# A change to a kernel

A Trainium2 kernel in raw Bass. Each change is traced through the code before it is run; then its result is given, and at the end why.

## The inputs

From the reference program:

~~~python
kernel_name = 'mk_xattn_ffn_d1_seqx_r2_444e0b'
~~~

The reference program's inputs, by name, type and shape:

~~~text
x: float32 [4, 2048, 512]
ctx_512: float32 [4, 77, 256]
L0_xattn_Wq: float32 [512, 512]
L0_xattn_bq: float32 [512]
L0_xattn_Wk: float32 [256, 512]
L0_xattn_bk: float32 [512]
L0_xattn_Wv: float32 [256, 512]
L0_xattn_bv: float32 [512]
L0_xattn_Wo: float32 [512, 512]
L0_xattn_bo: float32 [512]
L0_ffn_gate_w: float32 [8, 512]
L0_ffn_expert_w: float32 [8, 512, 512]
~~~

## The kernel

This version passes the check below. Parts that the changes do not touch are left out, as marked.

~~~python
import math
from contextlib import ExitStack
import concourse.bass as bass
from concourse import mybir
F32, F32R, F16, BF16, I32 = (mybir.dt.float32, mybir.dt.float32r, mybir.dt.float16,
                             mybir.dt.bfloat16, mybir.dt.int32)
ALU = mybir.AluOpType
ACT = mybir.ActivationFunctionType
X = mybir.AxisListType.X
P = 128
B, LQ, DM = 4, 2048, 512
LK, DC = 77, 256
H = 16
DK = DM // H
E = 8
EPS = 1e-5
KT = DM // P
CT = DC // P
HG = P // DK
TPC = 4
CH = TPC * P
NCHUNK = B * LQ // CH
CPB = NCHUNK // B
P_DVE = 2
KR = 3 * DK + 1
VR = 96
VC = DK + 1
NTOK = B * LQ
REGION = NTOK + P
ROW = DM + 3
C_RSTD, C_NMR, C_ID = DM, DM + 1, DM + 2
NTILE = NTOK // P + E
UNROLL = 8
NAHEAD = 2
SCALE = 1.0 / float(DK) ** 0.5
TOP = 16384.0
TOP_QK = 2048.0
ROW_ONE = 16384.0
ZEROS_MADE = 4
def order(text):
    names = [(w.rstrip("0123456789"), w) for w in text.split()]
    return [(kind, *(int(d) for d in w[len(kind):])) for kind, w in names]
STEPS = order("""
    T0 T1 NM C0 T2 C1 T3 O0 C2 S00 S01 Q0 S02 S03 O1 S10 M00 C3 S11 M01 Q1 S12 PV0 S13 M02 GC M03 M10 S20 S21 M11 M12
    O2 M13 S22 S23 Q2 R S30 S31 PV1 M20 Q3 S32 M21 S33 M22 PV2 M23 O3 M30 GX PV3 M31 M32 M33
""")
VECTOR = order("""
    T0 T1 NM C0 T2 C1 K T3 O0 B0 P00 P01 C2 Q0 O1 M00 B1 L0 C3 M01 L1 P10 P11 L2 Q1 M02 GC M03 L3 M10 M11 H P20 LE P21
    M12 V00 V01 O2 M13 B2 Q2 R V10 V11 M20 SL P30 Q3 V20 M21 M22 M23 V21 P31 O3 M30 B3 GX VE V30 M31 M32 M33 V31
""")
SCALAR = order("""
    T0 T1 C0 T2 C1 T3 S00 S01 C2 Q0 S02 S03 C3 S10 S11 Q1 S12 S13 EX0 S20 S21 S22 S23 Q2 X0 S30 S31 Q3 S32 X1 X2 S33 X3
""")
GPSIMD = order("""
    A0 A1 A2 P02 P03 A3 P12 P13 F P22 P23 P32 P33 G D
""")
STEPS_FIRST = order("""
    CX0 CX1 K0 K1 K2 K3 T0 AT T1 T2 AB CG DV0 T3 DV1 Q0 BT M00 M01 Q1 M02 DV2 M03 M10 M11 BB Q2 Q3 M12 M13 M20 DV3 M21
# ... lines 59 to 71 stand in the diff
""")
STEPS_ZERO = order("""
    GY NM DW0 T0 T1 T2 T3 S00 S01 DW1 DW2 S02 DW3 S03 Q0 S10 S11 M00 PV0 M01 S12 M02 Q1 S13 S20 DT M03 S21 M10 PV1 S22
    M11 M12 S23 Q2 M13 DG S30 S31 Q3 M20 M21 DB S32 M22 S33 M23 PV2 M30 DK M31 GX M32 M33 PV3
""")
VECTOR_ZERO = order("""
    GY NM DV2 DW0 DV3 T0 T1 WO0 T2 T3 P00 P01 DW1 DW2 CV L0 DW3 Q0 WO1 M00 P10 L1 V00 M01 M02 Q1 P11 V01 L2 P20 DT M03
    M10 P21 M11 V10 L3 M12 WO2 LE Q2 M13 DG P30 P31 Q3 M20 M21 V11 WO3 DB M22 M23 V20 M30 DK V21 M31 GX M32 M33 V30
    V31 GB
""")
SCALAR_ZERO = order("""
    DV3 WO1 T0 T1 T2 T3 S00 S01 S02 S03 Q0 S10 WO2 S11 S12 Q1 S13 S20 S21 S22 WO3 S23 Q2 S30 DG S31 Q3 EX2 X0 S32 S33
    X1 X2 EX3 X3
""")
GPSIMD_ZERO = order("""
    P02 P03 P12 P13 P22 F P23 P32 P33 TR A0 A1 A2 A3
""")
STEPS_LAST = order("""
    NM C0 C1 C2 C3 O0 S00 S01 O1 S02 GC S03 S10 O2 R S11 S12 O3 S13 E00 E01 PV0 S20 S21 S22 E02 S23 PV1 E03 S30 E10
    E11 S31 S32 S33 PV2 PV3
""")
VECTOR_LAST = order("""
    NM C0 C1 C2 C3 O0 B0 O1 P00 GC H P01 P10 O2 B1 R B2 O3 P11 V00 E00 SL E01 P20 V01 E02 P21 B3 V10 E03 VE P30 P31
    V11 V20 V21 E10 V30 V31 E11
""")
SCALAR_LAST = order("""
    C0 C1 C2 C3 S00 S01 S02 S03 S10 S11 S12 S13 E00 E01 S20 S21 E02 S22 S23 E03 S30 S31 S32 S33 E10 E11
""")
STEPS_END = order("""
    E12 C0 C1 C2 C3 E13 E20 E21 GC O0 R E22 E23 O1 E30 E31 O2 E32 O3 E33 E40 E41 E42 E43 E50 TT E51 E52 E53 E60 E61
    E62 E63 E70 E71 E72 E73
""")
VECTOR_END = order("""
    E12 C0 C1 C2 C3 E13 E20 E21 GC H O0 R PD TA E22 E23 B0 O1 E30 B1 VF0 E31 SL O2 E32 O3 B2 B3 E33 VF1 E40 E41 E42
    E43 E50 TT E51 E52 E53 E60 E61 E62 E63 E70 E71 E72 E73
""")
SCALAR_END = order("""
    E12 C0 C1 C2 C3 E13 E20 E21 E22 E23 E30 E31 E32 E33 E40 E41 E42 E43 E50 E51 E52 E53 E60 E61 E62 E63 E70 E71 E72
    E73
""")
FRONT, CORE, TAIL = {"T", "Q", "M", "GX"}, {"NM", "S", "PV", "P", "V", "K", "A"}, {"C", "O", "GC", "R", "B", "H", "VE", "SL", "G", "D"}
NEXT = {"X", "L", "LE", "F"}
SUMS = {"EX"}
BANKED = {"T", "C", "NM", "Q", "M", "O", "GX", "GC", "R", "E", "DW", "DT", "DG", "DB", "DK", "GY", "TT"}
SPLIT = {"T", "C", "Q", "E", "DG"}
WB, SB = 4, 2
LOADED = CPB * (B - 1)
def steps_of(front, core, tail, new=False, table=STEPS, sums=False):
    return [s for s in table if (s[0] in FRONT and front) or (s[0] in CORE and core) or (s[0] in TAIL and tail)
            or (s[0] in NEXT and new) or (s[0] in SUMS and sums)]
assert VECTOR.index(("GC",)) < VECTOR.index(("GX",))
assert STEPS[-1] == ("M", KT - 1, TPC - 1)
for _pe, _dve, _act in ((STEPS, VECTOR, SCALAR), (STEPS_FIRST, VECTOR_FIRST, SCALAR_FIRST),
                        (STEPS_ZERO, VECTOR_ZERO, SCALAR_ZERO), (STEPS_LAST, VECTOR_LAST, SCALAR_LAST), (STEPS_END, VECTOR_END, SCALAR_END)):
    for _kinds, _table in ((BANKED, _dve), (SPLIT, _act)):
        assert [s for s in _pe if s[0] in _kinds] == [s for s in _table if s[0] in _kinds]
STARTS = {id(STEPS): (STEPS_FIRST, STEPS_ZERO), id(VECTOR): (VECTOR_FIRST, VECTOR_ZERO),
          id(SCALAR): (SCALAR_FIRST, SCALAR_ZERO), id(GPSIMD): (GPSIMD_FIRST, GPSIMD_ZERO)}
ENDINGS = {id(STEPS): (STEPS_LAST, STEPS_END), id(VECTOR): (VECTOR_LAST, VECTOR_END),
           id(SCALAR): (SCALAR_LAST, SCALAR_END)}
class Chunk:
    def __init__(self, b, c):
        self.b, self.c = b, c
    def plus(self, k):
        return Chunk(self.b, self.c + k)
    @property
    def static(self):
        return isinstance(self.b, int)
    @property
# ... lines 141 to 160 left out
    def number(self, what, kinds):
        own = [s for s in self.steps() if s[0] in kinds]
        first, second, full = (len([s for s in t if s[0] in kinds])
# ... lines 164 to 167 left out
        if self.is_(0):
            return first + k
        if self.is_(NCHUNK):
            before = len([s for s in STEPS_LAST if s[0] in kinds])
            return first + second + full * (NCHUNK - 2) + before + k
        return (self.n - 1) * full + (first + second + k)
def build(nc, x, ctx, Wq, bq, Wk, bk, Wv, bv, Wo, bo, gate_w, expert_w, out):
# ... lines 175 to 178 left out
    def sem(name):
        if name not in sems:
            sems[name] = es.enter_context(nc.semaphore(name))
        return sems[name]
# ... lines 183 to 247 left out
    place = {"q_st": 0, "spare": 16384, "pp": 32768, "pf": 49152, "cc": 57344, "cT": 65536, "nmT": 73728, "xt3": 75776,
# ... lines 249 to 281 left out
    def load_keys(eng, b, dst, name, parts=range(3)):
        for part in parts:
            half = part // 2
            for j in range(HG):
                src = k_nat[half][j * DK:(j + 1) * DK, :, bass.ds(b, 1), :].rearrange("p g a s -> p (g a) s")
                eng.dma_start(dst[part * DK:(part + 1) * DK, j:H:HG, :], src).then_inc(sem(name), 16)
    def build_k(tt, b):
        for j in range(HG):
            src = k_nat[0][j * DK:(j + 1) * DK, :, bass.ds(b, 1), :].rearrange("p g a s -> p (g a) s")
            ins = tt.tensor_copy(k_cur[j * DK:(j + 1) * DK, :, j * LK:(j + 1) * LK], src)
        ins.then_inc(sem("k_built"), 1)
    def stack_k(tt, b):
        wait_alone(tt, "keys_in", 16 * 3 * HG * b)
        tt.tensor_copy(k_now[0:3 * DK, :, :], k_next[0:3 * DK, :, :]).then_inc(sem("stack_built"), 1)
    def copy_v(b):
        for dst, src in zip(v_now, v_all):
            ins = nc.vector.tensor_copy(dst[:], src[:, bass.ds(b, 1), :, :].rearrange("p a h k -> p (a h) k"))
        ins.then_inc(sem("v_built"), 1)
    row = at("row", [P, UNROLL, ROW], F32, "cc")
    tab = at("tab", [P, 2, NTILE], I32, "q_st", 16384 - 576)
    def first_row(sp, t):
        return sp.value_load(tab[0:1, 0, bass.ds(t, 1)], min_val=0, max_val=E * REGION)
    def load_rows(sp, first, u):
        sp.dma_start(row[:, u, :], rows[bass.ds(first, P), :]).then_inc(sem(f"row_in{u}"), 16)
    with ExitStack() as st:
        q_st = at("q_st", [P, H, CH], F16, "q_st")
        nmT = at("nmT", [H, CH], F16, "nmT")
        pf = at("pf", [LK, HG, CH], F32, "pf")
        pp = [at(f"p_{s}", [VR, 2, HG, CH], F16, "pp", n * 8192) for n, s in enumerate(("hi", "lo"))]
        cc = at("cc", [P, TPC, DM], F32, "cc")
        cT = [at(f"cT_{s}", [P, KT, CH], F16, "cT", n * 4096) for n, s in enumerate(("hi", "lo"))]
        used_up = [0]
        def late(name, shape, dt=F32):
            size = 4 * math.prod(shape[1:])
            used_up[0] += -(-size // 32) * 32
            assert used_up[0] <= 16384 - 576
            return at(name, shape, dt, "q_st", used_up[0] - -(-size // 32) * 32)
        zrow = late("zrow", [P, ROW])
        row_p = late("row_p", [P, 1])
        region = late("region", [P, E])
        ntf = late("ntf", [P, E])
        nti = late("nti", [P, E], I32)
        sums = [late(f"sums{n}", [P, 4 + E]) for n in range(4)]
        jump = late("jump", [P, E])
        start = late("start", [P, 1])
        pair = late("pair", [P, 2, E])
        cols = late("cols", [P, 2])
        pads = late("pads", [P, E], I32)
        sbank = [st.enter_context(nc.psum_tensor(f"scoresT{c}", [P, 512], F32)) for c in range(SB)]
        obank = [st.enter_context(nc.psum_tensor(f"pv{c}", [P, 512], F32)) for c in range(2)]
        wbank = [st.enter_context(nc.psum_tensor(f"work{c}", [P, 512], F32)) for c in range(WB)]
        blk = st.enter_context(nc.Block())
        def spare(name, shape, dt, where):
            return at(name, shape, dt, "spare", where)
        raw_q = at("raw_q", [P, KT, DM], F32, "cc")
        raw_o = at("raw_o", [P, KT, DM], F32, "xt3")
        woT = at("woT", [P, KT, DM], F32, "cT")
        cx = at("cx", [LK, B, DC], F32, "pf")
        raw_k = at("raw_k", [P, CT, DM], F32, "pf", 4096)
        kf = at("kf", [P, KT, B, LK], F32, "q_st")
        raw_v = spare("raw_v", [P, CT, DM], F32, 0)
        cxT = spare("cxT", [P, CT, B, LK], F32, 4096)
        bmat = spare("bmat", [P, 2, KT, P], F32, 6592)
        wgT = spare("wgT", [E, DM], F32, 10688)
        gT = spare("gT", [P, KT, E], F32, 12736)
        wgf = spare("wgf", [P, KT, E], F32, 12864)
        g8 = spare("g8", [E, DM], F32, 12992)
        onesf = spare("onesf", [P, P], F32, 15040)
        gmean = spare("gmean", [E, 1], F32, 15552)
        bvec = spare("bvec", [P, 4, KT], F32, 15584)
# ... lines 352 to 358 stand in the diff
        diag_a = spare("diag_a", [2, 2], BF16, 15840)
        diag_b = spare("diag_b", [4, 4], BF16, 15872)
        bound = spare("bound", [P, 6], F32, 15904)
        zero = spare("zero", [P, 1], F32, 15936)
        ebuf = [slot_at(f"ebuf_{n}", [P, 2, DM], F32, 5 + n, SLOT // 2) for n in range(2)]
        scale_bank = sbank[1]
        v_bank = [obank[1], obank[0], sbank[0], sbank[1]]
        v_order = [0, 1, 2, 3]
        pieces = expert_w.rearrange("e (t p) h -> (e t) p h", p=P)
        def sum_number(i, k):
            return k if i.before_loop else i.n + 3
        def sum_par(i, k):
            return k % 2 if i.before_loop else (i.slot + 1) % 2
        def piece(p):
            return pieces[bass.ds(2 * p, 2), :, :].rearrange("a p h -> p a h")
        full = steps_of(True, True, True)
        assert len([st_ for st_ in full if st_[0] in BANKED]) % WB == 0
        def use(i, *what):
            return i.number(what, BANKED)
        def bank_of(i, *what):
            return wbank[i.number(what, BANKED) % WB]
        def iterations(eng, iteration):
            iteration(Chunk(0, -1))
            iteration(Chunk(0, 0))
            for n in range(1, NCHUNK + 1):
                iteration(Chunk((n - 1) // CPB, (n - 1) % CPB + 1))
        def has_ln(i):
            return i.n + 2 < NCHUNK
        class OwnCount:
            def __init__(self, per):
                self.per, self.before, self.done, self.base = per, 0, 0, 0
            def begin(self, i):
                self.before += self.done
                self.base = self.before
                self.done = 0
            def value(self):
                return self.base + self.done
        def p_lo(tt, eng, i, g, j):
            wait_alone(eng, "exp_done", H * i.n + g * HG + j + 1 + SB)
            return tt.tensor_tensor(pp[1][0:LK, g % 2, j, :], pf[:, j, :], pp[0][0:LK, g % 2, j, :], ALU.subtract)
        @blk.sync
        def _(sp):
            def load(dst, src, name):
                sp.dma_start(dst, src).then_inc(sem(name), 16)
            def prologue():
                load(cx[:], ctx.rearrange("b s d -> s b d"), "ld_cx")
                load(raw_k[:], Wk.rearrange("(t p) n -> p t n", p=P), "ld_wk")
                for t in range(TPC):
                    load(xt[0][:, t, :], x[0, t * P:(t + 1) * P, :], "x_in0" if t == TPC - 1 else f"x_first{t}")
                for k in range(KT):
                    load(raw_q[:, k, :], Wq[k * P:(k + 1) * P, :], f"ld_wq{k}")
                load(raw_v[:], Wv.rearrange("(t p) n -> p t n", p=P), "ld_wv")
                load(raw_o[:], Wo.rearrange("(t p) n -> p t n", p=P), "ld_wo")
                load(xt[1][:], xv[1], "x_in1")
                load(bo_rep[:], bo.rearrange("(a n) -> a n", a=1).to_broadcast([P, DM]), "ld_bo_rep")
                with nc.allow_non_contiguous_dma(reason="two bias vectors by feature"):
                    load(bvec[:, BV, :], bv.rearrange("(t p) -> p t", p=P), "ld_bias")
                    load(bvec[:, BO, :], bo.rearrange("(t p) -> p t", p=P), "ld_bias")
                load(xt[2][:], xv[2], "x_in2")
                for k in range(2):
                    load(ebuf[k][:], piece(k), f"e_pre{k}")
                load(er_pre[:], expert_w[E - 1].rearrange("(t p) h -> p t h", p=P), f"e_in{E - 1}")
            def stack_queries(i, g):
                if i.is_(-1) and g >= 2:
                    return
                if g % 2 and not i.is_(-1):
                    wait_alone(sp, "scores_ready", H * i.n + (g + 1) * HG)
                if g % 2 or i.n < 1 or i.n > LOADED:
                    sp.wait_ge(sem("work_used"), use(i, "Q", g) + 1)
                if g % 2:
                    stack_pair(g // 2)
            def stack_pair(pair):
                for part, half in ((0, 0), (1, 1), (2, 0)):
                    for j in range(HG):
                        sp.dma_start(
                            q_st[part * DK:(part + 1) * DK, 2 * pair * HG + j:2 * (pair + 1) * HG:HG, :],
# ... lines 435 to 488 left out
        def _(pool):
# ... lines 490 to 608 left out
            for half in range(2):
                two = slice(2 * half, 2 * half + 2)
# ... lines 611 to 621 left out
        def _(pe):
# ... lines 623 to 627 left out
            def value_heads(b):
                if b == 0:
                    pe.wait_ge(sem("ld_wv"), 16)
                if b == 1:
                    pe.wait_ge(sem("gT_ready"), 1)
# ... lines 633 to 636 left out
            def context(k):
# ... lines 638 to 648 left out
                ins.then_inc(sem("g_filled"), 1)
            def keys(g):
# ... lines 651 to 656 left out
            def scale_step(kind):
# ... lines 658 to 665 left out
                if kind == "BT":
                    pe.wait_ge(sem("mb_ready"), 1)
                    pe.wait_ge(sem("scale_a"), 1)
                    nc.tensor.transpose(scale_bank[0:4, 0:P], mb[:], ident[:]).then_inc(sem("b_turned"), 1)
# ... lines 670 to 673 left out
            first = {"CX": context, "CG": gate, "K": keys, "DV": value_heads}
            def product(dst, a, bm, first=True, final=True):
                for n, (ia, ib) in enumerate(HL):
                    ins = nc.tensor.matmul(dst, a[ia], bm[ib], start=first and n == 0, stop=final and n == 2)
# ... lines 678 to 716 left out
            def banked(i, kind, *at):
# ... lines 718 to 769 left out
                if kind == "DW":
                    k, = at
                    for f in range(KT):
                        ins = nc.tensor.transpose(ps[:, f * P:(f + 1) * P], raw_o[:, f, k * P:(k + 1) * P], ident[:])
                    return ins
                if kind == "DT":
                    used(i, "DW", KT - 1)
                    return sum_of(ps[0:E, :], [(gT[:, k, :], woT[:, k, :]) for k in range(KT)])
# ... lines 778 to 782 left out
                if kind == "DB":
                    pe.wait_ge(sem("bmat_ready"), 1)
                    return sum_of(ps[:, :], [(bmat[:, 1, k, :], raw_o[:, k, :]) for k in range(KT)])
# ... lines 786 to 795 left out
                    return ins
                if kind == "TT":
                    pe.wait_ge(sem("columns_ready"), 1)
                    for n in range(2):
                        ins = nc.tensor.transpose(ps[0:1, n * P:(n + 1) * P], cols[:, n:n + 1], ident[:])
                    return ins
                pe.wait_ge(sem("one_hot"), i.n)
                for t in range(TPC):
                    for s_ in range(t + 1):
                        nc.tensor.matmul(ps[:, t * E:(t + 1) * E], tri[:] if s_ == t else ones[:], oh[:, s_, :],
                                         start=s_ == 0, stop=s_ == t)
                for s_ in range(TPC):
                    ins = nc.tensor.matmul(ps[:, TPC * E:(TPC + 1) * E], ones[:], oh[:, s_, :],
                                           start=s_ == 0, stop=s_ == TPC - 1)
                if i.is_(NCHUNK - 3):
                    pe.wait_ge(sem("e_maxed"), 1)
                    ins = nc.tensor.transpose(ps[0:1, P:2 * P], mx_e[:], ident[:])
                if i.is_(NCHUNK - 2):
                    pe.wait_ge(sem("e_max"), 1)
                    ins = nc.tensor.matmul(ps[:, P:P + 1], ones[0:1, :], mx_2[:], start=True, stop=True)
                return ins
            def iteration(i):
                for kind, *at in i.steps():
                    if kind == "S":
                        scores(i, *at)
                    elif kind == "PV":
                        values(i, *at)
                    elif kind in first:
                        first[kind](*at)
                    elif kind in ("AT", "AB", "BT", "BB"):
                        scale_step(kind)
                    else:
                        banked(i, kind, *at).then_inc(sem("work_filled"), 1)
            iterations(pe, iteration)
        @blk.scalar
        def _(act):
            def prologue():
                with nc.allow_non_contiguous_dma(reason="two bias vectors by feature"):
                    act.dma_start(bvec[:, BK, :], bk.rearrange("(t p) -> p t", p=P)).then_inc(sem("ld_bk"), 16)
                    act.dma_start(bvec[:, BQ, :], bq.rearrange("(t p) -> p t", p=P)).then_inc(sem("ld_bq"), 16)
                act.dma_start(g8[:], gate_w).then_inc(sem("ld_gate"), 16)
            def clear(n):
                act.wait_ge(sem("zero_ready"), 1)
                flat = pp[n][:].rearrange("p a j s -> p (a j s)").bitcast(F32)
                nc.scalar.activation(flat, zero[0:VR, :].to_broadcast([VR, HG * CH]), ACT.Copy)
            def context():
                act.wait_ge(sem("cx_filled"), 1)
                nc.scalar.activation(cxT[:, 0, :, :], sbank[0][:, 0:B * LK].rearrange("p (b s) -> p b s", b=B), ACT.Copy)\
                    .then_inc(sem("cxT0"), 1)
            def keys(g):
                if g == 0:
                    act.wait_ge(sem("ld_bk"), 16)
                act.wait_ge(sem("k_filled"), g + 1)
                nc.scalar.activation(kf[:, g, :, :], wbank[g][:, 0:B * LK].rearrange("p (b s) -> p b s", b=B),
                                     ACT.Identity, bias=bvec[:, BK, g:g + 1]).then_inc(sem("k_drained"), 1)
            def first_rows(t):
                normalised_x(Chunk(0, 0), t)
            def scaled(dst, src, col):
                return nc.scalar.activation(dst, src, ACT.Identity, scale=scl[0:src.shape[0], col:col + 1])
            def query_weight(g):
                act.wait_ge(sem("scale_a"), 1)
                scaled(wq[0][:, :, g * P:(g + 1) * P], raw_q[:, :, g * P:(g + 1) * P], S_WQ).then_inc(sem("wq_hi"), 1)
            def key_hi():
                act.wait_ge(sem("scale_a"), 1)
                act.wait_ge(sem("k_nat_clear"), 1)
                scaled(k_nat[0][:, :, 0:B, :], kf[:], S_K).then_inc(sem("k_hi"), 1)
            def value_hi(b):
                act.wait_ge(sem("scale_b"), 1)
                act.wait_ge(sem("v_clear"), 1)
# ... lines 865 to 870 stand in the diff
            def bias_columns():
                act.wait_ge(sem("ld_bias"), 2 * 16)
                nc.scalar.activation(bmat[:], bvec[:, BO:BV + 1, :].unsqueeze(3).to_broadcast([P, 2, KT, P]),
                                     ACT.Copy).then_inc(sem("bmat_ready"), 1)
            act.nop().then_inc(sem("exp_done"), SB)
            def normalised_x(n, t):
                if t == 0:
                    act.wait_ge(sem("factors_ready"), n.n + 1)
                nc.scalar.activation(xn[:, t, :], xt[n.slot][:, t, :], ACT.Identity, scale=rstd[:, t:t + 1],
                                     bias=nmr[:, t:t + 1]).then_inc(sem("xn_ready"), 1)
            def sum_piece(i, k):
                par = sum_par(i, k)
                src = ebuf[par][:]
                if i.before_loop and k >= 2:
                    act.wait_ge(sem(f"e_in{E - 1}"), 16)
                    src = er_pre[:, 2 * par:2 * par + 2, :]
                else:
                    loads = 1 if i.before_loop else i.b * (CPB // 2) + (i.c + 1) // 2 + 1
                    act.wait_ge(sem(f"e_pre{par}"), 16 * loads)
                if not i.before_loop or k >= 2:
# ... lines 891 to 897 stand in the diff
                        first[kind](*at)
                    elif kind == "EX":
                        sum_piece(i, *at)
                    elif kind == "X":
                        act.wait_ge(sem("work_filled"), use(i, "T", *at) + 1)
                        normalised_x(i.plus(2), *at)
                    elif kind in SPLIT:
                        act.wait_ge(sem("work_filled"), use(i, kind, *at) + 1)
                        ps = bank_of(i, kind, *at)
                        if kind == "E":
                            e, k = at
                            if (e, k) == (0, 0):
                                act.wait_ge(sem("e_scale"), 1)
                                act.wait_ge(sem("work_used"), use(Chunk(B - 1, CPB - 1), "O", TPC - 1) + 1)
                            ins = nc.scalar.activation(e_w[:, e, 0, k, :], ps[:, :], ACT.Identity,
                                                       scale=scl[:, S_E:S_E + 1])
                        elif kind == "DG":
                            flat = ps[:, 0:KT * E]
                            nc.scalar.activation(wgf[:].rearrange("p k e -> p (k e)"), flat, ACT.Copy)
                            ins = scaled(wg[0][:].rearrange("p k e -> p (k e)"), flat, S_WG)
                        elif kind == "Q":
                            ins = nc.scalar.activation(q[0][:, at[0], :], ps[:, :], ACT.Identity,
                                                       bias=bq_s[:, at[0]:at[0] + 1])
                        else:
                            dst = (xnT if kind == "T" else cT)[0][:, :, at[0] * P:(at[0] + 1) * P]
                            ins = nc.scalar.activation(dst, ps[:, :].rearrange("p (k n) -> p k n", k=KT), ACT.Copy)
                        ins.then_inc(sem("hi_ready"), 1)
                    elif kind == "S":
                        g, j = at
                        G = KT * i.n + g
                        if j == 0:
                            act.wait_ge(sem("values_ready"), 2 * G + 2)
                        if j < P_DVE:
                            act.wait_ge(sem("p_lo_ready"), P_DVE * (G - 1) + j + 1 + HG)
                        else:
                            act.wait_ge(sem("p_lo_pool"), (HG - P_DVE) * (G - 1) + j - P_DVE + 1 + HG)
                        n = g * HG + j
                        act.wait_ge(sem("scores_ready"), H * i.n + n + 1)
                        nc.scalar.activation(pf[:, j, :], sbank[n % SB][0:LK, :], ACT.Exp, scale=exp_scale[0:LK, :])
                        nc.scalar.activation(pp[0][0:LK, g % 2, j, :], sbank[n % SB][0:LK, :], ACT.Exp,
                                             scale=exp_scale[0:LK, :]).then_inc(sem("exp_done"), 1)
            prologue()
            iterations(act, iteration)
        @blk.vector
        def _(dve):
            own = OwnCount(21)
            def mark(ins):
                own.done += 1
                ins.then_inc(sem("dve_step"), 1)
            def do(ins):
                mark(ins)
                dve.wait_ge(sem("dve_step"), own.value())
            dve.nop().then_inc(sem("stack_built"), 1)
            dve.nop().then_inc(sem("normalised"), 2)
            dve.nop().then_inc(sem("values_ready"), 4)
            dve.nop().then_inc(sem("pay_stats"), 1)
            dve.nop().then_inc(sem("p_lo_ready"), HG)
            dve.nop().then_inc(sem("p_lo_pool"), HG)
            def ln_stats(n, t):
                if t == 0:
                    dve.wait_ge(sem(f"x_in{n.slot}"), 16 * (n.batch + 1))
                ins = nc.vector.bn_stats(bst[:, t, :], xt[n.slot][:, t, :])
                if t == TPC - 1:
                    mark(ins)
            def ln_end(n):
                wait_alone(dve, "dve_step", own.value())
                if not n.is_(0):
                    wait_alone(dve, "std_ready", n.n)
                for t in range(TPC):
# ... lines 967 to 1002 left out
            def banked(i, kind, *at):
                dve.wait_ge(sem("work_filled"), use(i, kind, *at) + 1)
                ps = bank_of(i, kind, *at)
                if kind == "M":
                    g, t = at
                    return nc.vector.tensor_reduce(negmax[:, t, g * HG:(g + 1) * HG],
                                                   ps[:, 0:HG * LK].rearrange("p (j s) -> p j s", j=HG), X, ALU.max,
# ... lines 1010 to 1012 left out
                if kind == "DW":
                    return nc.vector.tensor_copy(woT[:, at[0], :], ps[:, :])
# ... lines 1015 to 1055 left out
            def expert_max(ps):
                once(nc.vector.tensor_reduce(mx_1[:], ps[0:1, P:2 * P], X, ALU.max))
# ... lines 1058 to 1061 left out
            def expert_scale(ps):
                c = slice(S_E, S_E + 1)
# ... lines 1064 to 1075 left out
            def one_hot(i):
                if i.is_(NCHUNK - 3):
                    dve.wait_ge(sem("e_summed"), 2 * E)
                    nc.vector.tensor_reduce(mx_e[:], e_sum[:], X, ALU.max).then_inc(sem("e_maxed"), 1)
                dve.wait_ge(sem("work_used"), use(i, "GC") + 1)
                do(nc.vector.tensor_reduce(lmax[:], lg[:], X, ALU.max))
                do(nc.vector.tensor_tensor(lg[:], lg[:], lmax[:].unsqueeze(2).to_broadcast([P, TPC, E]), ALU.is_ge))
                do(nc.vector.tensor_tensor(lg[:], lg[:], weight8[:].unsqueeze(1).to_broadcast([P, TPC, E]), ALU.mult))
                do(nc.vector.tensor_reduce(lmax[:], lg[:], X, ALU.max))
# ... lines 1085 to 1091 left out
            def ln2_half(i, half):
# ... lines 1093 to 1095 left out
                two = slice(2 * half, 2 * half + 2)
# ... lines 1097 to 1107 left out
            def slots(i):
# ... lines 1109 to 1111 left out
                do(nc.vector.tensor_reduce(slotf[:], lg[:], X, ALU.add))
# ... lines 1113 to 1115 left out
            XY = mybir.AxisListType.XY
            early = steps(dve, "dve_prep")
            def absmax(dst, src, axis=XY):
                return nc.vector.tensor_reduce(dst, src, axis, ALU.max, apply_absolute_value=True)
            def clear(half):
# ... lines 1121 to 1124 left out
            def clear_small():
                nc.vector.memset(zero[:], 0.0).then_inc(sem("zero_ready"), 1)
                early(nc.vector.memset(mb[:], 0.0))
# ... lines 1128 to 1134 left out
            def context():
                dve.wait_ge(sem("cx_filled"), 2)
                nc.vector.tensor_copy(cxT[:, 1, :, :], sbank[1][:, 0:B * LK].rearrange("p (b s) -> p b s", b=B))\
                    .then_inc(sem("cxT1"), 1)
            def gate_mean():
                dve.wait_ge(sem("ld_gate"), 16)
                early(nc.vector.tensor_reduce(gmean[:], g8[:], X, ALU.add))
                early(nc.vector.tensor_scalar(gmean[:], gmean[:], 1.0 / DM, None, ALU.mult))
                nc.vector.tensor_scalar(g8[:], g8[:], gmean[:, 0:1], None, ALU.subtract).then_inc(sem("gate_centred"), 1)
            def gate_copy():
                dve.wait_ge(sem("g_filled"), 1)
                nc.vector.tensor_copy(gT[:].rearrange("p k e -> p (k e)"), obank[0][:, 0:KT * E])\
                    .then_inc(sem("gT_ready"), 1)
            def context_max():
                dve.wait_ge(sem("ld_cx"), 16)
                absmax(mb[0:LK, 0:1], cx[:])
            def bias_max():
                dve.wait_ge(sem("ld_bq"), 16)
                early(absmax(mq[:, KT:KT + 1], bvec[:, BQ, :], X))
                nc.vector.tensor_scalar(mq[:, KT:KT + 1], mq[:, KT:KT + 1], 1.0 / DM, None, ALU.mult)\
                    .then_inc(sem("mq_ready"), 1)
            def first_stats(t):
                dve.wait_ge(sem("x_in0" if t == TPC - 1 else f"x_first{t}"), 16)
                ins = nc.vector.bn_stats(bst[:, t, :], xt[0][:, t, :])
                if t == TPC - 1:
                    early(ins)
            def first_stats_end():
                for t in range(TPC):
                    ins = nc.vector.bn_aggr(mv[:, t, :], bst[:, t, :])
                early(ins)
                nc.vector.tensor_scalar(ve[:], mv[:, :, 1], EPS, None, ALU.add).then_inc(sem("ln_stats"), 1)
            def query_max(k):
                dve.wait_ge(sem(f"ld_wq{k}"), 16)
                absmax(mq[:, k:k + 1], raw_q[:, k, :], X).then_inc(sem("mq_ready"), 1)
            def key_max():
                dve.wait_ge(sem("k_drained"), KT)
                absmax(ma[:, 0:1], kf[:].rearrange("p g b s -> p (g b s)"), X).then_inc(sem("ma_ready"), 1)
            def a_maxima():
                dve.wait_ge(sem("mq_ready"), KT + 1)
                nc.vector.tensor_reduce(ma[:, 1:2], mq[:], X, ALU.max).then_inc(sem("ma_ready"), 1)
            def reduced(top, ps, diag, name):
                early(nc.vector.tensor_reduce(top[:], ps, X, ALU.max))
                n = top.shape[0]
                nc.vector.tensor_scalar(diag[:], ident[0:n, 0:n], top[:], None, ALU.mult).then_inc(sem(name), 1)
            def powers(c, src):
                early(nc.vector.tensor_scalar(bound[:, c], src, 1e-25, None, ALU.max))
                early(nc.vector.tensor_scalar(inv[:, c].bitcast(I32), bound[:, c].bitcast(I32), 0x7F800000, None,
                                              ALU.bitwise_and))
            def a_reduced():
                dve.wait_ge(sem("a_turned"), 1)
                reduced(top_a, scale_bank[0:2, 0:P], diag_a, "diag_a")
            def a_scales():
                dve.wait_ge(sem("a_spread"), 1)
                c = slice(S_K, S_WQ + 1)
                powers(c, scale_bank[:, P:P + 2])
                nc.vector.tensor_scalar(inv[:, S_K:S_K + 1], inv[:, S_K:S_K + 1], 1.0 / TOP_QK, None, ALU.mult)
                early(nc.vector.tensor_scalar(inv[:, S_WQ:S_WQ + 1], inv[:, S_WQ:S_WQ + 1], 2.0 * DM / TOP_QK, None,
                                              ALU.mult))
                early(nc.vector.reciprocal(scl[:, c], inv[:, c]))
                nc.vector.tensor_scalar(bq_s[:], bvec[:, BQ, :], scl[:, S_WQ:S_WQ + 1], None, ALU.mult)
                nc.vector.scalar_tensor_tensor(out=exp_scale[:], in0=inv[:, S_WQ:S_WQ + 1], scalar=SCALE,
                                               in1=inv[:, S_K:S_K + 1], op0=ALU.mult, op1=ALU.mult)\
                    .then_inc(sem("scale_a"), 1)
            def query_weight(g):
                dve.wait_ge(sem("wq_hi"), g + 1)
                cols = slice(g * P, (g + 1) * P)
                low(wq[1][:, :, cols], raw_q[:, :, cols], scl[:, S_WQ:S_WQ + 1], wq[0][:, :, cols])\
                    .then_inc(sem("wq_lo"), 1)
            def key_lo():
                dve.wait_ge(sem("k_hi"), 1)
# ... lines 1205 to 1220 stand in the diff
                reduced(top_b, scale_bank[0:4, 0:P], diag_b, "diag_b")
            def b_scales():
                dve.wait_ge(sem("b_spread"), 1)
                early(nc.vector.tensor_copy(mb[:], scale_bank[:, P:P + 4]))
                nc.vector.tensor_copy(bound[:, S_WO:S_G + 1], mb[:, 2:4])
                nc.vector.scalar_tensor_tensor(out=bound[:, S_V:S_V + 1], in0=mb[:, 0:1], scalar=float(DC),
                                               in1=mb[:, 1:2], op0=ALU.mult, op1=ALU.mult)
                early(nc.vector.scalar_tensor_tensor(out=bound[:, S_WG:S_WG + 1], in0=mb[:, 2:3], scalar=float(DM),
                                                     in1=mb[:, 3:4], op0=ALU.mult, op1=ALU.mult))
                c = slice(S_V, S_WG + 1)
                powers(c, bound[:, c])
                early(nc.vector.tensor_scalar(inv[:, c], inv[:, c], 1.0 / TOP, None, ALU.mult))
                early(nc.vector.reciprocal(scl[:, c], inv[:, c]))
                nc.vector.tensor_tensor(inv_y[:], inv[:, S_WO:S_WO + 1], inv[:, S_V:S_V + 1], ALU.mult)
                nc.vector.tensor_tensor(inv_gc[:], inv[:, S_WG:S_WG + 1], inv[:, S_V:S_V + 1], ALU.mult)\
                    .then_inc(sem("scale_b"), 1)
            def gate_split():
                early(nc.vector.tensor_scalar(gt[0][:], gT[:], scl[:, S_G:S_G + 1], None, ALU.mult))
                low(gt[1][:], gT[:], scl[:, S_G:S_G + 1], gt[0][:]).then_inc(sem("gate_split"), 1)
            def value_lo(b):
                dve.wait_ge(sem("v_hi"), b + 1)
                low(v_all[1][0:LK, b, :, 0:DK], v_bank[b][0:LK, :].rearrange("p (h k) -> p h k", h=H),
                    scl[0:LK, S_V:S_V + 1], v_all[0][0:LK, b, :, 0:DK]).then_inc(sem("v_split"), 1)
            def first_values():
                dve.wait_ge(sem("v_split"), B)
                copy_v(0)
            def output_weight(k):
                dve.wait_ge(sem("wo_hi"), k + 1)
                low(wo[1][:, k, :], raw_o[:, k, :], scl[:, S_WO:S_WO + 1], wo[0][:, k, :]).then_inc(sem("wo_lo"), 1)
            def gate_sums():
                n = 0
                dve.wait_ge(sem("work_used"), use(Chunk(0, 0), "DK") + 1)
                early(nc.vector.scalar_tensor_tensor(out=gx[:, n], in0=gx[:, n], scalar=inv[:, S_G:S_G + 1],
                                                     in1=gate_c[:].unsqueeze(1).to_broadcast([P, TPC, E]),
# ... lines 1255 to 1261 stand in the diff
                "P": lambda i, g, j: p_lo(nc.vector, dve, i, g, j).then_inc(sem("p_lo_ready"), 1), "V": normalise, "B": ln2_stats, "VE": ln2_end, "VF": ln2_half, "H": one_hot, "SL": slots,
                "PD": pad_rows, "TA": tiles_of_experts,
                "L": lambda i, t: ln_stats(i.plus(2), t), "LE": lambda i: ln_end(i.plus(2)),
            }
            def iteration(i):
                own.begin(i)
                for kind, *at in i.steps(VECTOR):
                    if kind in first:
                        first[kind](*at)
                    elif kind in SPLIT:
                        lo(i, kind, *at)
                    elif kind in BANKED:
                        banked(i, kind, *at).then_inc(sem("work_used"), 1)
                    elif kind == "K":
                        if i.slot == CPB - 1 and not i.is_(NCHUNK - 1):
                            dve.wait_ge(sem("work_used"), use(i.plus(-1), "M", KT - 1, TPC - 1) + 1)
                            build_k(nc.vector, i.plus(1).batch)
                    else:
                        own_parts[kind](i, *at)
                        if (kind, *at) == ("V", KT - 1, 1) and i.slot == CPB - 1 and not i.is_(NCHUNK - 1):
                            copy_v(i.plus(1).batch)
            iterations(dve, iteration)
    U = UNROLL
    with ExitStack() as st:
        xn2 = at("xn2", [P, U, DM], F32, "q_st", 16384)
        x2T = [at(f"x2T_{s}", [P, 2, KT, P], F16, "pf", n * 2048) for n, s in enumerate(("hi", "lo"))]
        res = at("res", [P, U, DM], F32, "pp")
        tbank = [st.enter_context(nc.psum_tensor(f"mt{i}", [P, 512], F32)) for i in range(2)]
        obank2 = [st.enter_context(nc.psum_tensor(f"mo{i}", [P, 512], F32)) for i in range(2)]
        blk = st.enter_context(nc.Block())
        assert NTILE % U == 0
        def tiles(eng, body):
            with eng.Fori(0, NTILE // U - 1) as k:
                for u in range(U):
                    body(k * U + u, k, u)
            for u in range(U):
                body(NTILE - U + u, NTILE // U - 1, u)
        def has(t):
            return not isinstance(t, int) or t < NTILE
        @blk.sync
        def _(sp):
            for u in range(NAHEAD, U):
                load_rows(sp, first_row(sp, u), u)
            with sp.Fori(1, NTILE // U) as k:
                for u in range(U):
                    sp.wait_ge(sem(f"out{u}"), 16 * k)
                    load_rows(sp, first_row(sp, k * U + u), u)
        @blk.gpsimd
        def _(pool):
            def add(t, u):
                wait_alone(pool, "xn2_ready", t + 1)
                nc.gpsimd.tensor_tensor(row[:, u, 0:DM], row[:, u, 0:DM], xn2[:, u, :], ALU.add)\
                    .then_inc(sem("sum_ready"), 1)
            def body(t, k, u):
                if has(t + 1):
                    add(t + 1, (u + 1) % U)
                wait_alone(pool, "res_ready", t + 1 + 2)
                nc.gpsimd.indirect_dma_start(
                    out=out_rows, out_offset=bass.IndirectOffsetOnAxis(ap=row[:, u, C_ID:C_ID + 1].bitcast(I32), axis=0),
                    in_=res[:, u, :], in_offset=None, bounds_check=NTOK - 1, oob_is_err=False)\
                    .then_inc(sem(f"out{u}"), 16)
            add(0, 0)
            tiles(pool, body)
            for u in range(U):
                wait_alone(pool, f"out{u}", 16 * (NTILE // U))
        @blk.tensor
        def _(pe):
            HL = ((0, 0), (1, 0), (0, 1))
# ... lines 1330 to 1405 left out
~~~

## The check

Each version is built for the chip and then run in the instruction-level simulator with its race detector on. The run must end, and the outputs must be finite and agree with the reference within bounds. A version can fail by a data race, a semaphore race, a deadlock, NaN or inf, wrong values, a read of memory that it has not written, or a refusal by the build. The simulator fills memory that was never written with NaN and refuses most reads of bytes that still belong to an earlier tile.

## Change 1, to the kernel above

~~~diff
--- before.py
+++ after.py
@@ -59,13 +59,12 @@
     M22 M23 M30 M31 M32 M33
 """)
 VECTOR_FIRST = order("""
-    VC0 Z KZ VC1 CM CB ST0 ST1 GM ST2 ST3 MQ0 BQ SA MQ1 MQ2 MQ3 OM0 MK MA L0 AR OM1 L1 AS T0 T1 L2 GT T2 WQ0 T3 OM2
-    OM3 L3 BM WQ1 Q0 M00 KL BR LE WQ2 M01 Q1 M02 M03 WQ3 BS M10 GS M11 DV0 Q2 DV1 Q3 M12 M13 M20 M21 M22 M23 M30 M31
-    M32 M33
+    VC0 Z KZ VC1 CM CB ST0 ST1 GM ST2 ST3 MQ0 BQ SA MQ1 MQ2 MQ3 MK MA L0 AR L1 AS T0 T1 L2 GT T2 WQ0 T3 L3 BM WQ1 Q0
+    M00 KL BR LE WQ2 M01 Q1 M02 M03 WQ3 BS M10 GS M11 DV0 Q2 DV1 Q3 M12 M13 M20 M21 M22 M23 M30 M31 M32 M33
 """)
 SCALAR_FIRST = order("""
-    PZ0 CA KE0 KE1 KE2 KE3 XN0 XN1 XN2 T0 T1 T2 XN3 WQ0 T3 KH BV WQ1 Q0 WQ2 PZ1 WQ3 Q1 X0 DV0 Q2 DV1 Q3 EX0 X1 DV2 X2
-    EX1 WO0 X3
+    PZ0 CA KE0 KE1 KE2 KE3 XN0 XN1 XN2 T0 T1 T2 XN3 WQ0 T3 OS0 OS1 KH BV WQ1 Q0 WQ2 PZ1 WQ3 Q1 X0 DV0 Q2 DV1 Q3 EX0 X1
+    DV2 X2 EX1 WO0 X3
 """)
 GPSIMD_FIRST = order("""
     LN VO KC F KD
@@ -352,7 +351,7 @@
         BQ, BK, BO, BV = range(4)
         mq = spare("mq", [P, KT + 1], F32, 15648)
         ma = spare("ma", [P, 2], F32, 15680)
-        mo = spare("mo", [P, KT], F32, 15712)
+        mo = spare("mo", [P, 2], F32, 15712)
         mb = spare("mb", [P, 4], F32, 15744)
         top_a = spare("top_a", [2, 1], F32, 15776)
         top_b = spare("top_b", [4, 1], F32, 15808)
@@ -865,6 +864,12 @@
                 act.wait_ge(sem("v_filled"), b + 1)
                 scaled(v_all[0][0:LK, b, :, 0:DK], v_bank[b][0:LK, :].rearrange("p (h k) -> p h k", h=H), S_V)\
                     .then_inc(sem("v_hi"), 1)
+            def output_sum(k):
+                if k == 0:
+                    act.wait_ge(sem("ld_wo"), 16)
+                part = slice(2 * k, 2 * k + 2)
+                nc.scalar.activation(woT[:, part, :], raw_o[:, part, :], ACT.Abs, accum_out=mo[:, k:k + 1])\
+                    .then_inc(sem("wo_summed"), 1)
             def output_weight(k):
                 act.wait_ge(sem("scale_b"), 1)
                 scaled(wo[0][:, k, :], raw_o[:, k, :], S_WO).then_inc(sem("wo_hi"), 1)
@@ -891,7 +896,8 @@
                     act.wait_ge(sem("e_summed"), sum_number(i, k) - 1)
                 nc.scalar.activation(ebuf[par][:], src, ACT.Abs, accum_out=e_sum[:, bass.ds(sum_number(i, k), 1)])\
                     .then_inc(sem("e_summed"), 1)
-            first = {"PZ": clear, "CA": context, "KE": keys, "XN": first_rows, "WQ": query_weight, "KH": key_hi, "DV": value_hi, "WO": output_weight, "BV": bias_columns}
+            first = {"PZ": clear, "CA": context, "KE": keys, "XN": first_rows, "WQ": query_weight, "KH": key_hi, "DV": value_hi, "WO": output_weight, "BV": bias_columns,
+                     "OS": output_sum}
             def iteration(i):
                 for kind, *at in i.steps(SCALAR):
                     if kind in first:
@@ -1205,16 +1211,12 @@
                 low(k_nat[1][:, :, 0:B, :].rearrange("p g b s -> p g (b s)"), kf[:].rearrange("p g b s -> p g (b s)"),
                     scl[:, S_K:S_K + 1], k_nat[0][:, :, 0:B, :].rearrange("p g b s -> p g (b s)"))\
                     .then_inc(sem("k_lo"), 1)
-            def output_max(k):
-                if k == 0:
-                    dve.wait_ge(sem("ld_wo"), 16)
-                ins = absmax(mo[:, k:k + 1], raw_o[:, k, :], X)
-                if k == KT - 1:
-                    early(ins)
             def b_maxima():
                 dve.wait_ge(sem("ld_wv"), 16)
+                dve.wait_ge(sem("gT_ready"), 1)
                 absmax(mb[:, 1:2], raw_v[:])
-                nc.vector.tensor_reduce(mb[:, 2:3], mo[:], X, ALU.max)
+                dve.wait_ge(sem("wo_summed"), 2)
+                nc.vector.tensor_tensor(mb[:, 2:3], mo[:, 0:1], mo[:, 1:2], ALU.max)
                 absmax(mb[:, 3:4], gT[:]).then_inc(sem("mb_ready"), 1)
             def b_reduced():
                 dve.wait_ge(sem("b_turned"), 1)
@@ -1255,7 +1257,7 @@
                                                      op0=ALU.mult, op1=ALU.add))
             first = {"Z": clear_small, "CB": context, "VC": clear_values, "KZ": clear_keys, "GM": gate_mean, "GT": gate_copy,
                      "CM": context_max, "BQ": bias_max, "ST": first_stats, "SA": first_stats_end, "MQ": query_max,
-                     "MK": key_max, "MA": a_maxima, "AR": a_reduced, "AS": a_scales, "WQ": query_weight, "KL": key_lo, "OM": output_max, "BM": b_maxima,
+                     "MK": key_max, "MA": a_maxima, "AR": a_reduced, "AS": a_scales, "WQ": query_weight, "KL": key_lo, "BM": b_maxima,
                      "BR": b_reduced, "BS": b_scales, "GS": gate_split, "DV": value_lo, "CV": first_values,
                      "WO": output_weight, "GB": gate_sums}
             own_parts = {
~~~

### Trace

1. The diff, hunk by hunk.
- `VECTOR_FIRST`: OM0 to OM3 removed; the other entries keep their order.
- `SCALAR_FIRST`: `OS0 OS1` inserted between T3 and KH.
- `mo`: `[P, KT]` becomes `[P, 2]` at offset 15712 of "spare".
- ACT gains `output_sum(k)`: it waits on `ld_wo`, reads `raw_o`, writes `woT` and `mo`, and increments the new semaphore `wo_summed`.
- ACT's `first` gains "OS".
- DVE loses `output_max`, which held a wait on `ld_wo` and one `early`. `b_maxima` gains waits on `gT_ready` and `wo_summed`, and a `tensor_tensor` max over two `mo` columns.
- DVE's `first` loses "OM".

2. Tables and asserts. The build compares the BANKED and SPLIT entries of the PE, DVE and ACT tables. OS and OM belong to neither set, and T, Q and M keep their order. Every OS entry in the table has a handler under "OS", and no OM entry remains in `VECTOR_FIRST`. Closed.

3. Shapes and operands. For k = 0, `part = slice(0, 2)`; for k = 1, `slice(2, 4)`. Input and output are each [128, 2, 512] fp32 in SBUF, and the accumulator column is `mo[:, 0:1]` or `mo[:, 1:2]`. That is the form of `sum_piece`, with the same Abs function and [P, 2, DM] extent, so no new kind of operand appears. The DVE max takes two [P, 1] fp32 SBUF inputs starting at partition 0, the same quadrant, so the two-input hazard of the Trainium skill's VectorE page does not arise. `mo` shrinks to 8 bytes at 15712, before `mb` at 15744. Legal.

4. Is `woT` free when OS writes it? `woT` lies at "cT", 65536, and is 4 * 512 * 4 = 8192 bytes, ending at 73728 where `nmT` begins. `raw_q` at "cc" covers 57344 to 65536, so WQ1 to WQ3, which still read it, are not touched. `raw_k` occupies 53248 to 57344. `raw_o` begins at 75776. The other tenant shown, `cT`, is written by C steps, and neither the FIRST nor the ZERO tables contain C. The remaining addresses in `place` are left out, but no printed buffer overlaps those 8192 bytes.

5. Does the later legitimate fill of `woT` race with OS? In chunk 0, DVE executes DW: `nc.vector.tensor_copy(woT[:, at[0], :], ps[:, :])`. Before that, in iteration -1, DVE executed BM, which contains `dve.wait_ge(sem("wo_summed"), 2)`. Each OS increments that semaphore by 1 upon completion, so 2 means both scratch writes have finished. DW0 to DW3 then overwrite all four rows, and PE's DT reads after `used(i, "DW", KT - 1)`. The scratch absolute values never reach a reader. Closed by the wait in BM.

6. Who writes `raw_o` before OS reads it? The sync queue loads it with `load(raw_o[:], ..., "ld_wo")`, a single 16-increment. OS0 waits for 16; OS1 follows on the same engine. DVE no longer waits on `ld_wo` itself. Its later direct reads are WO, after `wo_hi`, which ACT raises after its own wait on `ld_wo`; PE's DW and DB read `raw_o` in chunk 0. PE's BT waits on `mb_ready`, which DVE raises after `wo_summed`, so PE is also ordered after the load. The slot's later reuse for x waits on code left out, but ACT's last read of `raw_o` remains WO3, after OS.

7. Is `mo` complete when DVE reads it? The wait on 2 requires both ACT instructions to have completed, accumulator outputs included, as `e_summed` is used for `e_sum`. The Trainium skill's activation tables page says the accumulator output adds results along the free dimension; it does not say how the accumulator is reset. `sum_piece` uses the identical form with separate columns.

8. The removed `early`. OM3's `early` waited for DVE's preceding work. What relied on it? BM reads `gT`, written by DVE in GT; the VectorE page warns that a same-engine read after write needs a semaphore. The new `dve.wait_ge(sem("gT_ready"), 1)` supplies it, since GT itself raises `gT_ready`. `raw_v` comes by DMA, with `ld_wv`. `mb` was cleared with `early` in Z, and CM wrote column 0 early on; BT reads it after `mb_ready`, which the last BM instruction raises. LE reads `bst` behind a wait on `dve_step`. BR begins with its own `early`. AS uses `early` between its dependent steps. `early` builds its counts from `steps(dve, "dve_prep")`, whose body is left out; no printed line waits on a literal value of `dve_prep`.

9. Can the new waits form a cycle? DVE at BM needs OS0 and OS1. ACT reaches them after T3, XN3 and WQ0. WQ0 needs `scale_a` from AS, which precedes BM in DVE's order. T3 needs PE, which passes AT and AB (DVE's MA and AR come earlier), CG, DV0 (`ld_wv`), and then T3. `gT_ready` comes from GT, earlier on DVE, so PE's DV1 proceeds. DVE's own T3 and WQ0 need nothing of ACT beyond WQ0 and T3. OS itself waits only on the DMA. After BM, WQ1 waits for `wq_hi` 2, which ACT gives after KH and BV; KH needs `scale_a` and `k_nat_clear`, both from earlier DVE work, and BV needs two bias loads. PE's Q0 precedes BT, and BT needs BM, already released. No cycle closes.

10. Values: a sum replaces a maximum. Each `mo` column is the sum of 1024 absolute weights in one partition, so the maximum over columns and partitions is at least the largest |Wo|. `powers` keeps the exponent, and `scl` = TOP / 2^floor, so scaled weights stay under 32768, below the fp16 limit. Overflow is excluded.

11. Does the looser bound cost precision? For ordinary spread weights with deviation s, the sum is near 850 s and its power of two lies between about 425 s and 850 s; scaled Wo is about 19 to 39. The low half is near 2^-7 and still normal in fp16, so hi plus lo keeps about 22 bits. `inv_y` uses the same `inv[:, S_WO:S_WO + 1]`, so the scale is undone exactly.

12. S_WG is tighter: its bound is 512 * mb2 * mb3. With mb2 near 850 s and mb3 near 4 deviations of the gate g, the bound is about 1.7e6 s g. The product is about 22 s g, so scaled `wg` is about 0.2 to 0.4. Its high half has an error near 2^-14, and the low half falls in fp16 subnormals with step 2^-24. The absolute rounding is 2^-25, about 1e-7 of a typical entry. That matches the 22-bit split if subnormals are kept. The Trainium skill does not say how VectorE writes fp16 subnormals; a flush would leave roughly 1e-4 relative error in routing, a residual risk.

13. Weighing. The riskiest new access is the scratch write to `woT`, closed by `dve.wait_ge(sem("wo_summed"), 2)` ahead of DW. No fault was found; what remains open is an unseen tenant of the `cT` bytes and the reduced headroom of `wg`. The forecast is that the version passes.

Verdict before the run: it passes the check (chance of passing: 82 in 100).

### Result

The version passed the check.

## Why change 1 passed

A near version failed with a data race:

~~~text
RaceCondition: Single-core race (core 0)
READ(gT_103) without proper synchronization with prior op WRITE(gT_103) which is DVE instruction #44, but this READ is only synchronized with DVE instructions through #40.
Prior Instruction I-13305 : DVE TensorCopy wait:S[g_filled]>=1 out=[dt.float32@gT_103_set:[[32, 128], [1, 32]]] in=[dt.float32@pv0_set:[[512, 128], [1, 32]]]  update:S[gT_ready]++1
Current Instruction I-13317 : DVE TensorReduce out=[dt.float32@mb_112_set+3:[[4, 128], [1, 1]]] in=[dt.float32@gT_103_set:[[32, 128], [8, 4], [1, 8]]] op=AluOpType.max axis=AxisListType.XY apply_absolute_value=True  update:S[mb_ready]++1
~~~

From that version to this one:

~~~diff
--- before.py
+++ after.py
@@ -1214,4 +1214,5 @@
             def b_maxima():
                 dve.wait_ge(sem("ld_wv"), 16)
+                dve.wait_ge(sem("gT_ready"), 1)
                 absmax(mb[:, 1:2], raw_v[:])
                 dve.wait_ge(sem("wo_summed"), 2)
~~~

The weakest place was `gT` on the Vector engine: GT writes it, and `b_maxima` reads it last with `absmax(mb[:, 3:4], gT[:])`. Same-queue order did not satisfy the checker. Before the change, OM3's `early(ins)` stood between GT and BM and likely supplied the ordering; the body of `early` is not printed. The change deletes it.

The new `dve.wait_ge(sem("gT_ready"), 1)` replaces it, because `gate_copy` raises that semaphore on the very copy that writes `gT`. The near version lacks only this line, and its message names the pair: TensorCopy I-13305, DVE instruction #44, against TensorReduce I-13317, synchronized only through #40.

The deciding rule comes from the message: a same-engine read on the Vector engine needs a completion wait that covers the write, or an explicit drain. The Trainium skill's VectorE page likewise says DRAIN does not make such a read safe. It also measured that one intervening DVE op removes staleness, and several stand here, so whether the near version misreads on a chip is not run.

The other new risk, scratch in `woT`, is held by `dve.wait_ge(sem("wo_summed"), 2)` before DW.

The trace in hindsight. The forecast was right. Step 8 decided it: it asked what the removed `early` had protected, found the read of `gT`, and closed it with the wait on `gT_ready`. One sentence of step 4 is false: it says that no printed buffer besides `cT` overlaps the bytes of `woT`, but `row`, at "cc" with 8 * 515 * 4 = 16480 bytes, runs from 57344 to 73824 and covers them. This does no harm, since the printed loads of `row` stand in the second block, after the last use of `woT`. Some rest on left-out lines: step 8 on what `early` waits for, step 9 on `k_nat_clear` being "earlier DVE work", step 4 on the unseen entries of `place`. The pass shows that no tenant of those bytes collided in the simulator, and that the coarser scales, estimated in steps 11 and 12 for ordinary weights, stay within the bounds there. It leaves fp16 subnormals on the chip open.

To carry over. When a change removes an instruction that carried a same-engine wait, list every later access on that engine which relied on it, and check that a wait on the earlier instruction's own semaphore, or on that of a later compute instruction of that engine, made by that engine or by another engine whose later increment it waits for, or an explicit drain, still covers each one.
